# A change to a kernel

A Trainium2 kernel in raw Bass. Each change is traced through the code before it is run; then its result is given, and at the end why.

## The inputs

From the reference program:

~~~python
kernel_name = 'mk_perceiver_d1_seqx_r2_522e7c'
~~~

The reference program's inputs, by name, type and shape:

~~~text
x: float32 [1, 256, 512]
ctx_1024: float32 [1, 25088, 512]
L0_xattn_Wq: float32 [512, 512]
L0_xattn_Wk: float32 [512, 512]
L0_xattn_Wv: float32 [512, 512]
L0_xattn_gq: float32 [32]
L0_xattn_bq: float32 [32]
L0_xattn_gk: float32 [32]
L0_xattn_bk: float32 [32]
L0_xattn_Wp: float32 [512, 512]
L0_xattn_bp: float32 [512]
L0_attn_qkv_w: float32 [512, 1536]
L0_attn_qkv_b: float32 [1536]
L0_attn_out_w: float32 [512, 512]
L0_attn_out_b: float32 [512]
L0_ffn_ln_g: float32 [512]
L0_ffn_ln_b: float32 [512]
L0_ffn_router_w: float32 [512, 8]
L0_ffn_up_W: float32 [8, 512, 2048]
L0_ffn_up_b: float32 [8, 2048]
L0_ffn_down_W: float32 [8, 2048, 512]
L0_ffn_down_b: float32 [8, 512]
L0_ffn_spec0_W: float32 [2, 2048, 2048]
L0_ffn_spec0_b: float32 [2, 2048]
L0_ffn_ln0_g: float32 [2, 2048]
L0_ffn_ln0_b: float32 [2, 2048]
L0_ffn_spec1a_W: float32 [2, 2048, 1024]
L0_ffn_spec1a_b: float32 [2, 1024]
L0_ffn_spec1b_W: float32 [2, 1024, 2048]
L0_ffn_spec1b_b: float32 [2, 2048]
L0_ffn_ln1_g: float32 [2, 2048]
L0_ffn_ln1_b: float32 [2, 2048]
L0_ffn_spec2_W: float32 [2, 2048, 2048]
L0_ffn_spec2_b: float32 [2, 2048]
~~~

## The kernel

This version passes the check below. Parts that the changes do not touch are left out, as marked.

~~~python
from contextlib import ExitStack
import concourse.bass as bass
from concourse import mybir
TOK, C, H, D = 256, 512, 16, 32
NK = 25088
P = 128
TT, CT = TOK // P, C // P
KT = NK // P
HG = P // D
NG = H // HG
F, E, HALVES = 2048, 8, 2
FT = F // P
UNROLL = 4
CHUNK = 2048
WR = 4
RAW = 2
LAYERS = [
    ("up0", "gelu", 4, "xn", "h1", 0, False),
    ("spec0", "norm", 16, "h1", "pre", 0, True),
    ("up1", "gelu", 4, "xn", "h1", 1, False),
    ("spec1a", "gelu", 16, "h1", "h2", 1, False),
    ("spec1b", "norm", 8, "h2", "pre", 1, True),
# ... lines 23 to 30 left out
OUT_TILES = {"up0": 16, "up1": 16, "up2": 16, "up3": 16, "spec0": 16, "spec1a": 8, "spec1b": 16,
             "spec2": 16, "down0": 0, "down1": 0, "down2": 0, "down3": 0}
NORMS = ["spec0", "spec1b"]
NORM_OUT = {"spec0": "h1", "spec1b": "h2"}
STEPS = {
# ... lines 36 to 40 left out
NORM_AFTER = {layer: norm for (layer, _), (step, norm) in STEPS.items() if step == "apply"}
def layer_chunks(name, kt):
    return (E // HALVES) if name.startswith("down") else OUT_TILES[name] * kt * P // CHUNK
ROOT_STEPS = 4
ROOT_OPS = 3 + 3 * ROOT_STEPS
CHUNKS = {n: layer_chunks(n, kt) for n, _, kt, *_ in LAYERS}
CHUNKS_HALF = sum(CHUNKS.values())
TILES_HALF = sum(OUT_TILES.values())
EARLY = {n: max(0, OUT_TILES[n] - CHUNKS[n]) for n in CHUNKS}
EARLY_HALF = sum(EARLY.values())
CHUNK_BASE, FILL_BASE, EARLY_BASE, STAGE_BASE, GATED_BASE = {}, {}, {}, {}, {}
# ... lines 52 to 62 left out
GATED_HALF = _gated
SOURCE = {"spec0": "up0", "spec1a": "up1", "spec1b": "spec1a", "spec2": "up2",
          "down0": "spec0", "down1": "spec1b", "down2": "spec2", "down3": "up3"}
COLS, BIAS_COLS = {}, 0
# ... lines 67 to 70 left out
BIAS = {"up0": ("up_b", 0), "up1": ("up_b", 1), "up2": ("up_b", 2), "up3": ("up_b", 3),
        "spec0": ("spec0_b", 0), "spec1a": ("spec1a_b", 0), "spec1b": ("spec1b_b", 0),
        "spec2": ("spec2_b", 0)}
def perceiver_block(nc, a, out, NKT=KT):
    f32, f32r = mybir.dt.float32, mybir.dt.float32r
    ALU, ACT, AX = mybir.AluOpType, mybir.ActivationFunctionType, mybir.AxisListType.X
    nq = (NKT - 4) // UNROLL
    life = ExitStack()
    with life:
        def sb(name, shape, dt=f32, scope=life):
            return scope.enter_context(nc.sbuf_tensor(name, shape, dt))
        def ps(name, shape, scope):
            return scope.enter_context(nc.psum_tensor(name, shape, f32))
        def sem(name):
            return life.enter_context(nc.semaphore(name))
        named = {}
        def once(name):
            if name not in named:
                named[name] = sem(name)
            return named[name]
        setup = ExitStack()
        wq = sb("wq", [P, CT, C], f32, setup)
        wk = sb("wk_rows", [P, CT, C], f32, setup)
        wv = sb("wv", [P, CT, C], f32, setup)
        centre = sb("centre", [P, P], f32, setup)
        head_vecs = sb("head_vecs", [P, 4, D], f32, setup)
        x_t = sb("x_t", [P, CT, TOK], f32, setup)
        big = [sb(f"setup_big{i}", [P, TT, C], f32, setup) for i in range(2)]
        q_parts = sb("q_parts", [P, TT, H, 4, D], f32, setup)
        setup.close()
        w_hi = [sb(f"w_hi{i}", [P, CHUNK], f32r) for i in range(WR)]
        w_lo = [sb(f"w_lo{i}", [P, CHUNK], f32r) for i in range(WR)]
        w_raw = [sb(f"w_raw{i}", [P, CHUNK]) for i in range(RAW)]
        x = sb("x_rows", [P, TT, C])
        xn = sb("x_norm", [P, TT, C])
        ident = sb("ident", [P, P])
        neg_half = sb("neg_half", [P, 1])
        stat = sb("stat", [P, 4, 32])
        attn = ExitStack()
        raw = [sb(f"ctx_raw{i}", [P, CT, P], f32, attn) for i in range(4)]
        ctx_hi = [sb(f"ctx_hi{i}", [P, CT, P], f32r, attn) for i in range(2)]
        ctx_lo = [sb(f"ctx_lo{i}", [P, CT, P], f32r, attn) for i in range(2)]
        wk_hi = sb("wk_hi", [P, CT, C], f32r, attn)
        wk_lo = sb("wk_lo", [P, CT, C], f32r, attn)
        wv_hi = sb("wv_hi", [P, CT, C], f32r, attn)
        wv_lo = sb("wv_lo", [P, CT, C], f32r, attn)
        q4 = sb("q4", [P, H, TOK], f32r, attn)
        k_sq = sb("k_sq", [P, H, D], f32, attn)
        k_var = sb("k_var", [P, 3, H], f32, attn)
        k_eps = sb("k_eps", [P, 1], f32, attn)
        k_n = sb("k_n", [P, H, D - 1], f32, attn)
        k_hl = [sb(f"k_hl{i}", [P, H, 4, D], f32r, attn) for i in range(2)]
        kT = [sb(f"kT{g}", [P, HG * P], f32r, attn) for g in range(NG)]
        v_sb = [sb(f"v_sb{i}", [P, C], f32, attn) for i in range(2)]
        probs = [sb(f"probs{g}", [P, HG, TOK], f32, attn) for g in range(NG)]
        zeros = sb("zeros", [P, C], f32, attn)
        ident_r = sb("ident_r", [P, P], f32r, attn)
        psum_a = ExitStack()
        o_ps = ps("o_ps", [P, NG, TOK], psum_a)
        kv_ps = ps("kv_ps", [P, 2, C], psum_a)
        s_ps = ps("s_ps", [P, HG, TOK], psum_a)
        t_ps = ps("t_ps", [P, 2, HG * P], psum_a)
        psum_a.close()
        attn.close()
        mid = ExitStack()
        o_t = sb("o_t", [P, NG, TOK], f32, mid)
        wp = sb("wp", [P, CT, C], f32, mid)
        qkv_w = sb("qkv_w", [P, CT, 3 * C], f32, mid)
        qkv = sb("qkv", [P, TT, 3 * C], f32, mid)
        rows = sb("bias_rows", [P, 5, C], f32, mid)
        out_w = sb("out_w", [P, CT, C], f32, mid)
        qk_min = sb("qk_min", [P, TT, 2 * C], f32, mid)
        qk_max = sb("qk_max", [P, TT, 2 * C], f32, mid)
        v_one = sb("v_one", [P, TT, H, D + 1], f32, mid)
        qk_t = sb("qk_t", [P, 2, NG, TOK], f32, mid)
        mid_t = sb("mid_t", [P, CT, TOK], f32, mid)
        causal = sb("causal", [P, TOK + P], f32, mid)
        masked = [sb(f"masked{i}", [P, TOK + P], f32, mid) for i in range(4)]
        mid_a = sb("mid_a", [P, TT, C], f32, mid)
        mid_b = sb("mid_b", [P, TT, C], f32, mid)
        mid.close()
        psum_m = ExitStack()
        pm = ps("pm", [P, 4, 512], psum_m)
        po = ps("po", [P, 4, 512], psum_m)
        psum_m.close()
        ffn = ExitStack()
        hid = {n: (sb(f"{n}_hi", [P, FT, TOK], f32r, ffn), sb(f"{n}_lo", [P, FT, TOK], f32r, ffn))
               for n in ("h1", "h2")}
        pre = sb("pre", [P, FT, TOK], f32, ffn)
        stage = [sb(f"stage{i}", [P, TOK], f32, ffn) for i in range(4)]
        sq = [sb(f"sq{i}", [P, 4, TOK], f32, ffn) for i in range(2)]
        hid["xn"] = (sb("xn_hi", [P, CT, TOK], f32r, ffn), sb("xn_lo", [P, CT, TOK], f32r, ffn))
        gate = sb("gate", [P, E, TOK], f32, ffn)
        gate_t = sb("gate_t", [E, TOK], f32, ffn)
        down_b = sb("down_b", [E, C], f32, ffn)
        mean_w = sb("mean_w", [P, P], f32, ffn)
        moment = sb("moment", [P, 4, TOK], f32, ffn)
        sums = sb("sums", [P, 5, TOK], f32, ffn)
        vec = sb("bias_cols", [P, BIAS_COLS], f32, ffn)
        router_w = sb("router_w", [P, CT, E], f32, ffn)
        rt = sb("router_tmp", [P, 8, TT, E], f32, ffn)
        lower = sb("lower", [P, E, E], f32, ffn)
        psum_f = ExitStack()
        y_ps = ps("y_ps", [P, TT, C], psum_f)
        f_ps = ps("f_ps", [P, 4, 512], psum_f)
        m_ps = ps("m_ps", [P, 2, 512], psum_f)
        psum_f.close()
        ffn.close()
        def as_rows(t):
            return t.rearrange("p a b -> p (a b)").rearrange("p (t c) -> p t c", t=TT)
        nx_t, nx, r_b = pre[:, 0:CT], as_rows(pre[:, 8:12]), as_rows(pre[:, 12:16])
        cmp = [pre[:, 4 + i, 0:TT * E * E].rearrange("p (t e f) -> p t e f", t=TT, e=E) for i in range(2)]
        lnv, r_a = as_rows(sq[0][:]), as_rows(sq[1][:])
        raw_in = [sem(f"raw_in{i}") for i in range(4)]
        ctx_hi_made, ctx_lo_made = sem("ctx_hi_made"), sem("ctx_lo_made")
        k_made, v_made = sem("k_made"), sem("v_made")
        k_sq_made, k_sum_made = sem("k_sq_made"), sem("k_sum_made")
        k_var_made, k_dev_made = sem("k_var_made"), sem("k_dev_made")
        k_normed, k_hi_made, k_split = sem("k_normed"), sem("k_hi_made"), sem("k_split")
        t_made, kt_made = sem("t_made"), sem("kt_made")
        s_made, probs_made, av_made = sem("s_made"), sem("probs_made"), sem("av_made")
        v_copied = sem("v_copied")
        w_in = [sem(f"w_in{i}") for i in range(RAW)]
        w_hi_made, w_lo_made, w_used = sem("w_hi_made"), sem("w_lo_made"), sem("w_used")
        f_made = sem("f_made")
        f_read = sem("f_read")
        gated = sem("gated")
        h_hi_made, h_made = sem("h_hi_made"), sem("h_made")
        pre_summed, mean_made = sem("pre_summed"), sem("mean_made")
        mean_copied, centred = sem("mean_copied"), sem("centred")
        sq_made, sq_summed, var_made = sem("sq_made"), sem("sq_summed"), sem("var_made")
        root_step, scaled = sem("root_step"), sem("scaled")
        applied = sem("applied")
        done = sem("done")
        def wait(eng, s, v):
            if not isinstance(v, int) or v > 0:
                eng.wait_ge(s, v)
        def n_of(it, r, per=1, more=0):
            if isinstance(it, int):
                return per * (4 * it + r) + more
            return it * (4 * per) + (per * r + more)
        def is_first(it, r, t):
            return isinstance(it, int) and 4 * it + r == t
        def at(half, per_half, q, per_q, more):
            v = half * per_half + more
            return v if isinstance(q, int) and q == 0 else v + q * per_q
        def one(t, i):
            return t[:, i] if isinstance(i, int) else t[:, bass.ds(i, 1)].rearrange("p o t -> p (o t)")
        def per_row(ap2, n):
            return ap2.unsqueeze(2).to_broadcast([ap2.shape[0], ap2.shape[1], n])
        def repeat(ap2, n):
            return ap2.unsqueeze(1).to_broadcast([ap2.shape[0], n, ap2.shape[1]])
        def quads(eng, name, kt):
            n = layer_chunks(name, kt) // 4
            if n <= 2:
                yield from range(n)
            else:
                with eng.Fori(0, n) as q:
                    yield q
        block = life.enter_context(nc.Block())
        @block.sync
        def _(sp):
            for name, dst in (("x", x), ("wq", wq), ("wk", wk), ("wv", wv), ("head_vecs", head_vecs)):
                sp.dma_start(dst[:], a[name]).then_inc(once(name + "_in"), 16)
            def load_ctx(it, r):
                wait(sp, ctx_lo_made, n_of(it, r, 1, -3))
                t = n_of(it, r)
                tile = a["ctx"][t] if isinstance(t, int) else \
                    a["ctx"][bass.ds(t, 1)].rearrange("o p n -> (o p) n")
                sp.dma_start(raw[r][:].rearrange("p a b -> p (a b)"), tile).then_inc(raw_in[r], 16)
# ... lines 241 to 244 left out
            with sp.Fori(1, NKT // 4) as it:
                for r in range(4):
                    load_ctx(it, r)
            sp.wait_ge(av_made, NG * (NKT + 1))
            for name, dst in (("wp", wp), ("bias_rows", rows), ("qkv_w", qkv_w), ("out_w", out_w)):
                sp.dma_start(dst[:], a[name]).then_inc(once(name + "_in"), 16)
# ... lines 251 to 260 left out
            sp.dma_start(out, x[:]).then_inc(done, 16)
            sp.wait_ge(done, 16)
        @block.gpsimd
        def _(pool):
            g = nc.gpsimd
            own, count = sem("pool_own"), [0]
            def link(ins):
                count[0] += 1
                ins.then_inc(own, 1)
                pool.wait_ge(own, count[0])
            def deviations(n, tag):
                pool.wait_ge(once(tag + "_var"), 1)
                g.tensor_tensor(stat[:, 2, 0:n], stat[:, 3, 0:n], neg_half[:].to_broadcast([P, n]),
                                ALU.pow).then_inc(once(tag + "_dev"), 1)
            link(g.memset(neg_half[:], -0.5))
            link(g.memset(k_eps[:], 1e-5))
            link(g.memset(ident[:], 0.0))
            link(g.affine_select(out=ident[:], in_=ident[:], compare_op=ALU.not_equal, fill=1.0,
                                 base=0, pattern=[[-1, P]], channel_multiplier=1))
            c3 = centre[:].rearrange("p (b d) -> p b d", b=HG)
            link(g.memset(centre[:], -1.0 / D))
            link(g.affine_select(out=c3, in_=c3, compare_op=ALU.is_ge, fill=0.0, base=0,
                                 pattern=[[-D, HG], [0, D]], channel_multiplier=1))
            link(g.affine_select(out=c3, in_=c3, compare_op=ALU.is_ge, fill=0.0, base=D - 1,
                                 pattern=[[D, HG], [0, D]], channel_multiplier=-1))
            g.tensor_tensor(centre[:], centre[:], ident[:], ALU.add).then_inc(once("consts"), 1)
            for i in range(2):
                link(g.memset(k_hl[i][:].bitcast(f32), 0.0))
                link(g.memset(k_hl[i][:, :, 0:3:2, D - 1:D].bitcast(f32), 1.0))
            g.memset(zeros[:], 0.0).then_inc(once("zeros_made"), 1)
            deviations(TT, "x")
            deviations(TT * H, "q")
            def low_part(it, r):
                pool.wait_ge(ctx_hi_made, n_of(it, r, 1, 1))
                wait(pool, v_made, n_of(it, r, 1, -1))
                g.tensor_tensor(ctx_lo[r % 2][:], raw[r % 4][:], ctx_hi[r % 2][:].bitcast(f32),
                                ALU.subtract).then_inc(ctx_lo_made, 1)
            def deviation(it, r):
                pool.wait_ge(k_sum_made, n_of(it, r, 1, 1))
                g.tensor_tensor(k_var[:, 1], k_var[:, 0], k_eps[:].to_broadcast([P, H]), ALU.add)\
                    .then_inc(k_var_made, 1)
                pool.wait_ge(k_var_made, n_of(it, r, 1, 1))
                wait(pool, k_normed, n_of(it, r))
                g.tensor_tensor(k_var[:, 2], k_var[:, 1], neg_half[:].to_broadcast([P, H]), ALU.pow)\
                    .then_inc(k_dev_made, 1)
            def step(it, r, last=False):
                if not last:
                    low_part(it, r + 1)
                deviation(it, r)
            low_part(0, 0)
            step(0, 0)
            step(0, 1)
            with pool.Fori(0, nq) as it:
                for r in range(2, 6):
                    step(it, r)
            step(nq, 2)
            step(nq, 3, last=True)
            pool.wait_ge(once("attention_done"), 1)
            link(g.memset(causal[:], 1.0))
# ... lines 320 to 332 left out
            deviations(TT, "nx")
            pool.sem_inc(h_made, 4)
            def low_tiles(half, dst, base):
                def make(q):
                    for i in range(4):
                        pool.wait_ge(h_hi_made, at(half, TILES_HALF, q, 4, base + i + 1))
                        hi, lo = (one(t, q * 4 + i) for t in hid[dst])
                        g.tensor_tensor(lo, stage[i][:], hi.bitcast(f32), ALU.subtract)\
                            .then_inc(h_made, 1)
                return make
            with pool.Fori(0, HALVES) as half:
                for name, kind, kt, src, dst, e, last in LAYERS:
                    if kind == "gelu":
                        make = low_tiles(half, dst, STAGE_BASE[name])
                        with pool.Fori(0, OUT_TILES[name] // 4) as q:
                            make(q)
                    if name in NORM_AFTER:
                        norm = NORM_AFTER[name]
                        make = low_tiles(half, NORM_OUT[norm], STAGE_BASE[norm])
                        with pool.Fori(0, FT // 4) as q:
                            make(q)
        @block.scalar
        def _(act):
            s = nc.scalar
            def sigmoid(it, r, grp):
                act.wait_ge(s_made, n_of(it, r, NG, grp + 1))
                act.wait_ge(av_made, n_of(it, r, NG, grp + 1))
                s.activation(probs[grp][:], s_ps[:], ACT.Sigmoid).then_inc(probs_made, 1)
            def square(it, r):
                act.wait_ge(k_made, n_of(it, r, 1, 1))
                wait(act, k_sum_made, n_of(it, r))
                s.activation(k_sq[:].rearrange("p h d -> p (h d)"), kv_ps[:, 0], ACT.Square,
                             scale=float(D) ** -0.5).then_inc(k_sq_made, 1)
            def step(it, r, keys=True):
                if not (is_first(it, r, 0) or is_first(it, r, 1)):
                    sigmoid(it, r - 2, 2)
                if keys:
                    square(it, r)
                if not (is_first(it, r, 0) or is_first(it, r, 1)):
                    sigmoid(it, r - 2, 3)
                if not is_first(it, r, 0):
                    sigmoid(it, r - 1, 0)
                    sigmoid(it, r - 1, 1)
            step(0, 0)
            step(0, 1)
            with act.Fori(0, nq) as it:
                for r in range(2, 6):
                    step(it, r)
            step(nq, 2)
            step(nq, 3)
            step(nq, 4, keys=False)
            sigmoid(nq, 3, 2)
            sigmoid(nq, 3, 3)
            act.wait_ge(once("qk_min_made"), 1)
            s.activation(qk_min[:], qk_min[:], ACT.Exp).then_inc(once("qk_exp"), 1)
            act.wait_ge(once("logits_less_max"), 1)
            s.activation(rt[:, 1], rt[:, 0], ACT.Exp).then_inc(once("router_exp"), 1)
            act.sem_inc(f_read, 4)
            act.wait_ge(once("bias_cols_in"), 16)
            def high(half, q, base, i):
                act.wait_ge(w_in[i % RAW], at(half, 8 * CHUNKS_HALF, q, 32, 8 * base + 16 * (i // 2 + 1)))
                act.wait_ge(w_used, at(half, CHUNKS_HALF, q, 4, base + i + 1))
                s.activation(w_hi[i][:], w_raw[i % RAW][:], ACT.Copy).then_inc(w_hi_made, 1)
            def column(key, half, q, per_q, more):
                first, per = COLS[key]
                i = at(half, per, q, per_q, first + more)
                return vec[:, i:i + 1] if isinstance(i, int) else vec[:, bass.ds(i, 1)]
            with act.Fori(0, HALVES) as half:
                for i in range(4):
                    high(half, 0, 0, i)
                for name, kind, kt, src, dst, e, last in LAYERS:
                    if kind == "down" and name == LAYERS[-1][0]:
                        continue
                    per = OUT_TILES[name] // layer_chunks(name, kt)
                    for q in quads(act, name, kt):
                        for i in range(4):
                            for j in range(per):
                                n = i * per + j
                                slot = n % 4
                                if j < per - 1:
                                    act.wait_ge(f_made, at(half, EARLY_HALF, q, 4 * (per - 1),
                                                           EARLY_BASE[name] + i * (per - 1) + j + 1))
                                else:
                                    act.wait_ge(w_used, at(half, CHUNKS_HALF, q, 4,
                                                           CHUNK_BASE[name] + i + 1 + 4))
                                bias = column(BIAS[name][0], half, q, 4 * per, BIAS[name][1] * FT + n)
                                if kind == "gelu":
                                    act.wait_ge(h_made, at(half, TILES_HALF, q, 4 * per,
                                                           STAGE_BASE[name] + n + 1))
                                    s.activation(stage[slot][:], f_ps[:, slot, 0:TOK], ACT.Gelu,
# ... lines 423 to 428 left out
                    if step == "squares":
                        k0 = NORMS.index(norm)
                        for k in range(4):
                            act.wait_ge(centred, half * 8 + (4 * k0 + k + 1))
                            if k >= 2:
                                act.wait_ge(sq_summed, half * 8 + (4 * k0 + k - 1))
                            s.activation(sq[k % 2][:], pre[:, 4 * k:4 * k + 4], ACT.Square)\
                                .then_inc(sq_made, 1)
                    if step == "apply":
                        k0 = NORMS.index(norm)
                        with act.Fori(0, 4) as q:
                            act.wait_ge(scaled, at(half, 8, q, 1, 4 * k0 + 1))
                            for i in range(4):
                                act.wait_ge(h_made, at(half, TILES_HALF, q, 4, STAGE_BASE[norm] + i + 1))
                                s.activation(stage[i][:], one(pre, q * 4 + i),
                                             ACT.Gelu if k0 == 0 else ACT.Identity,
# ... lines 445 to 448 left out
        def _(dve):
            v = nc.vector
            own, count = sem("dve_own"), [0]
            def link(ins):
                count[0] += 1
                ins.then_inc(own, 1)
                dve.wait_ge(own, count[0])
                return ins
            def layernorm(dst, src, cen, sqr, eps, tag):
                n, w = dst.shape[1], dst.shape[2]
                link(v.tensor_reduce(stat[:, 1, 0:n], src, AX, ALU.add))
                link(v.tensor_scalar(stat[:, 0, 0:n], stat[:, 1, 0:n], 1.0 / w, None, ALU.mult))
                link(v.tensor_tensor(cen, src, per_row(stat[:, 0, 0:n], w), ALU.subtract))
                link(v.tensor_tensor(sqr, cen, cen, ALU.mult))
                link(v.tensor_reduce(stat[:, 1, 0:n], sqr, AX, ALU.add))
                v.tensor_scalar(stat[:, 3, 0:n], stat[:, 1, 0:n], 1.0 / w, eps, ALU.mult, ALU.add)\
                    .then_inc(once(tag + "_var"), 1)
                dve.wait_ge(once(tag + "_dev"), 1)
                link(v.tensor_tensor(dst, cen, per_row(stat[:, 2, 0:n], w), ALU.mult))
            dve.wait_ge(once("consts"), 1)
            link(v.tensor_copy(ident_r[:], ident[:]))
            dve.wait_ge(once("x_in"), 16)
            layernorm(xn[:], x[:], big[0][:], big[1][:], 1e-5, "x")
            dve.sem_inc(once("xn_made"), 1)
            dve.wait_ge(once("wv_in"), 16)
            link(v.tensor_copy(wv_hi[:], wv[:]))
            v.tensor_tensor(wv_lo[:], wv[:], wv_hi[:].bitcast(f32), ALU.subtract)\
                .then_inc(once("wv_split"), 1)
            dve.wait_ge(once("xn_turned"), 1)
            v.tensor_copy(x_t[:], s_ps[:]).then_inc(once("x_t_made"), 1)
            dve.wait_ge(once("wk_centred"), 1)
            for c in range(CT):
                wk_ps = (t_ps[:, c % 2] if c < 2 else
                         o_ps[:, 2 * (c % 2):2 * (c % 2) + 2].rearrange("p g t -> p (g t)"))
                link(v.tensor_copy(wk_hi[:, c], wk_ps))
                link(v.tensor_tensor(wk_lo[:, c], wk_ps, wk_hi[:, c].bitcast(f32), ALU.subtract))
            dve.sem_inc(once("wk_split"), 1)
            dve.wait_ge(once("q_made"), 1)
# ... lines 487 to 490 left out
            gq, bq, gk, bk = (repeat(head_vecs[:, i], TT * H) for i in range(4))
            link(v.tensor_tensor(qn, qn, gq, ALU.mult))
            link(v.tensor_tensor(qn, qn, bq, ALU.add))
            link(v.tensor_scalar(big[0][:], big[0][:], float(D) ** -0.5, None, ALU.mult))
            link(v.tensor_tensor(tmp, qn, bk, ALU.mult))
            link(v.tensor_reduce(stat[:, 0, 0:TT * H], tmp, AX, ALU.add))
            link(v.tensor_tensor(qn, qn, gk, ALU.mult))
            link(v.tensor_tensor(tmp[:, :, 0:D - 1], qn[:, :, 0:D - 1],
                                 qn[:, :, D - 1:D].to_broadcast([P, TT * H, D - 1]), ALU.subtract))
            link(v.tensor_copy(tmp[:, :, D - 1], stat[:, 0, 0:TT * H]))
            parts = q_parts[:].rearrange("p t h a d -> p (t h) a d")
            link(v.tensor_copy(parts[:, :, 0].bitcast(f32r), tmp))
            link(v.tensor_tensor(parts[:, :, 2], tmp, parts[:, :, 0], ALU.subtract))
            link(v.tensor_copy(parts[:, :, 1], parts[:, :, 0]))
            v.tensor_copy(parts[:, :, 3], parts[:, :, 2]).then_inc(once("q_split"), 1)
            for grp in range(NG):
                dve.wait_ge(once("q_turned"), grp + 1)
                v.tensor_copy(q4[:, HG * grp:HG * grp + HG], s_ps[:]).then_inc(once("q4_made"), 1)
            def high_part(it, r):
                if isinstance(it, int):
                    dve.wait_ge(raw_in[r % 4], 16 * (it + r // 4 + 1))
                else:
                    dve.wait_ge(raw_in[r % 4], it * 16 + 16 * (r // 4 + 1))
                wait(dve, v_made, n_of(it, r, 1, -1))
                v.tensor_copy(ctx_hi[r % 2][:], raw[r % 4][:]).then_inc(ctx_hi_made, 1)
            def copy_turned(it, r, grp):
                dve.wait_ge(t_made, n_of(it, r, NG, grp + 1))
                wait(dve, s_made, n_of(it, r, NG, grp - 3))
                v.tensor_copy(kT[grp][:], t_ps[:, grp % 2]).then_inc(kt_made, 1)
            def copy_values(it, r):
                dve.wait_ge(v_made, n_of(it, r, 1, 1))
                wait(dve, av_made, n_of(it, r, NG))
                v.tensor_copy(v_sb[r % 2][:], kv_ps[:, 1]).then_inc(v_copied, 1)
            def sum_squares(it, r):
                dve.wait_ge(k_sq_made, n_of(it, r, 1, 1))
                v.tensor_reduce(k_var[:, 0], k_sq[:], AX, ALU.add).then_inc(k_sum_made, 1)
            def normalise(it, r):
                dve.wait_ge(k_dev_made, n_of(it, r, 1, 1))
                keys = kv_ps[:, 0].rearrange("p (h d) -> p h d", h=H)[:, :, 0:D - 1]
                v.tensor_tensor(k_n[:], keys, per_row(k_var[:, 2], D - 1), ALU.mult)\
                    .then_inc(k_normed, 1)
            def split_keys(it, r):
                dve.wait_ge(k_normed, n_of(it, r, 1, 1))
                hi, lo = (k_hl[r % 2][:, :, i:i + 3:2, 0:D - 1] for i in range(2))
                twice = k_n[:].unsqueeze(2).to_broadcast([P, H, 2, D - 1])
                wait(dve, t_made, n_of(it, r, NG, -NG))
                v.tensor_copy(hi, twice).then_inc(k_hi_made, 1)
                dve.wait_ge(k_hi_made, n_of(it, r, 1, 1))
                v.tensor_tensor(lo, twice, hi.bitcast(f32), ALU.subtract).then_inc(k_split, 1)
            def step(it, r, keys=True, more=True):
                if not is_first(it, r, 0):
                    copy_values(it, r - 1)
                if more:
                    high_part(it, r + 1)
                if not (is_first(it, r, 0) or is_first(it, r, 1)):
                    copy_turned(it, r - 2, 3)
                if keys:
                    sum_squares(it, r)
                if not is_first(it, r, 0):
                    copy_turned(it, r - 1, 0)
                    copy_turned(it, r - 1, 1)
                if keys:
                    normalise(it, r)
                if not is_first(it, r, 0):
                    copy_turned(it, r - 1, 2)
                if keys:
                    split_keys(it, r)
            high_part(0, 0)
            step(0, 0)
            step(0, 1)
            with dve.Fori(0, nq) as it:
                for r in range(2, 6):
                    step(it, r)
            step(nq, 2)
            step(nq, 3, more=False)
            step(nq, 4, keys=False, more=False)
            copy_turned(nq, 3, 3)
            dve.wait_ge(av_made, NG * (NKT + 1))
            v.tensor_copy(o_t[:], o_ps[:]).then_inc(once("attention_done"), 1)
            dve.wait_ge(once("cross_made"), 1)
# ... lines 571 to 596 left out
            for h in range(H):
                dve.wait_ge(once("lin_scores"), h + 1)
                wait(dve, once("lin_used"), h - 3)
                v.tensor_tensor(masked[h % 4][:], pm[:, h % 4, 0:TOK + P], causal[:], ALU.mult)\
                    .then_inc(once("lin_masked"), 1)
# ... lines 602 to 627 left out
            link(v.tensor_copy(hid["xn"][0][:], nx_t))
            v.tensor_tensor(hid["xn"][1][:], nx_t, hid["xn"][0][:].bitcast(f32), ALU.subtract)\
                .then_inc(once("xn_split"), 1)
            dve.wait_ge(once("logits"), 1)
            lg = m_ps[:, 0, 0:TT * E].rearrange("p (t e) -> p t e", t=TT)
            link(v.tensor_reduce(rt[:, 2, :, 0], lg, AX, ALU.max))
            v.tensor_tensor(rt[:, 0], lg, per_row(rt[:, 2, :, 0], E), ALU.subtract)\
                .then_inc(once("logits_less_max"), 1)
            dve.wait_ge(once("router_exp"), 1)
# ... lines 637 to 662 left out
            def low(half, q, base, i):
                dve.wait_ge(w_hi_made, at(half, CHUNKS_HALF, q, 4, base + i + 1))
                v.tensor_tensor(w_lo[i][:], w_raw[i % RAW][:], w_hi[i][:].bitcast(f32), ALU.subtract)\
                    .then_inc(w_lo_made, 1)
            def high_tile(half, q, per_q, name, dst, e, last, n, gates_before):
                if name in NORMS:
                    dve.wait_ge(applied, at(half, 2 * FT, q, per_q, FT * e + n + 1))
                else:
                    dve.wait_ge(f_read, at(half, TILES_HALF, q, per_q, FILL_BASE[name] + n + 1 + 4))
                tile = stage[n % 4][:]
                if last:
                    v.tensor_tensor(tile, tile, one(gate, half * (E // 2) + e), ALU.mult)\
                        .then_inc(gated, 1)
                    dve.wait_ge(gated, at(half, GATED_HALF, q, per_q, gates_before + n + 1))
                v.tensor_copy(one(hid[dst][0], q * per_q + n), tile).then_inc(h_hi_made, 1)
            def free(half, dst, name):
                order = [l[0] for l in LAYERS]
                k = order.index(name)
                readers = [l[0] for l in LAYERS if l[3] == dst]
                before = [n for n in readers if order.index(n) <= k]
                if before:
                    end = CHUNK_BASE[before[-1]] + CHUNKS[before[-1]]
                else:
                    end = CHUNK_BASE[readers[-1]] + CHUNKS[readers[-1]]
                    dve.wait_ge(w_used, half * end + 4)
                    return
                dve.wait_ge(w_used, half * CHUNKS_HALF + (4 + end))
            def normalisation(half, what):
# ... lines 691 to 695 left out
                if step == "mean":
# ... lines 697 to 699 left out
                    for k in range(4):
                        part = pre[:, 4 * k:4 * k + 4]
                        v.tensor_tensor(part, part, repeat(moment[:, 0], 4), ALU.subtract)\
                            .then_inc(centred, 1)
                if step == "squares":
# ... lines 705 to 710 left out
                    def follow(ins):
                        done_before[0] += 1
                        ins.then_inc(root_step, 1)
                        dve.wait_ge(root_step, half * (2 * ROOT_OPS) + done_before[0])
# ... lines 715 to 763 left out
        def _(pe):
            t = nc.tensor
            def turn_rows(dst, src_rows):
                for i in range(TT):
                    for c in range(CT):
                        ins = t.transpose(dst(c, i), src_rows[:, i, c * P:(c + 1) * P], ident[:])
                return ins
            pe.wait_ge(once("consts"), 1)
            pe.wait_ge(once("wk_in"), 16)
            for c in range(CT):
                for b in range(CT):
                    dst = (t_ps[:, c % 2, b * P:(b + 1) * P] if c < 2 else
                           o_ps[:, 2 * (c % 2) + b // 2, (b % 2) * P:(b % 2 + 1) * P])
                    ins = t.matmul(dst, wk[:, b, c * P:(c + 1) * P], centre[:], start=True, stop=True)
            ins.then_inc(once("wk_centred"), 1)
            pe.wait_ge(once("xn_made"), 1)
            turn_rows(lambda c, i: s_ps[:, c, i * P:(i + 1) * P], xn).then_inc(once("xn_turned"), 1)
            pe.wait_ge(once("x_t_made"), 1)
            pe.wait_ge(once("wq_in"), 16)
# ... lines 783 to 787 left out
            pe.wait_ge(once("q_split"), 1)
            for grp in range(NG):
                wait(pe, once("q4_made"), grp)
                for h in range(HG):
                    for i in range(TT):
                        ins = t.transpose(s_ps[:, h, i * P:(i + 1) * P],
                                          q_parts[:, i, HG * grp + h].rearrange("p a d -> p (a d)"),
                                          ident[:])
                ins.then_inc(once("q_turned"), 1)
            pe.wait_ge(once("zeros_made"), 1)
            pe.wait_ge(once("wk_split"), 1)
            for i in range(2):
                ins = t.matmul(o_ps[:, 2 * i:2 * i + 2].rearrange("p g t -> p (g t)"), zeros[:, 0:P],
                               zeros[:], start=True, stop=True)
            ins.then_inc(av_made, NG)
            pe.wait_ge(once("wv_split"), 1)
            pe.wait_ge(once("q4_made"), NG)
            def project(it, r, which, c, n):
                hi, lo = ((wk_hi, wk_lo), (wv_hi, wv_lo))[which]
                left, right = ((ctx_hi, hi), (ctx_lo, hi), (ctx_hi, lo))[n]
                ins = t.matmul(kv_ps[:, which], left[r % 2][:, c], right[:, c],
                               start=(c == 0 and n == 0), stop=(c == CT - 1 and n == 2))
                if c == CT - 1 and n == 2:
                    ins.then_inc((k_made, v_made)[which], 1)
            def projection(it, r, first, last):
                for m in range(first, last):
                    if m == 0:
                        pe.wait_ge(ctx_lo_made, n_of(it, r, 1, 1))
                        wait(pe, k_normed, n_of(it, r))
                    if m == 12:
                        wait(pe, v_copied, n_of(it, r))
                    project(it, r, m // 12, m % 12 // 3, m % 3)
            def turn_keys(it, r, grp):
                if grp == 0:
                    pe.wait_ge(k_split, n_of(it, r, 1, 1))
                wait(pe, kt_made, n_of(it, r, NG, grp - 1))
                for h in range(HG):
                    parts = k_hl[r % 2][:, HG * grp + h].rearrange("p a d -> p (a d)")
                    ins = t.matmul(t_ps[:, grp % 2, h * P:(h + 1) * P], parts, ident_r[:],
                                   start=True, stop=True)
                ins.then_inc(t_made, 1)
            def scores(it, r, grp):
                pe.wait_ge(kt_made, n_of(it, r, NG, grp + 1))
                wait(pe, probs_made, n_of(it, r, NG, grp))
                for h in range(HG):
                    ins = t.matmul(s_ps[:, h], kT[grp][:, h * P:(h + 1) * P], q4[:, HG * grp + h],
                                   start=True, stop=True)
                ins.then_inc(s_made, 1)
            def attend(it, r, grp):
                pe.wait_ge(probs_made, n_of(it, r, NG, grp + 1))
                pe.wait_ge(v_copied, n_of(it, r, 1, 1))
                for h in range(HG):
                    ins = t.matmul(o_ps[D * h:D * h + D, grp], v_sb[r % 2][:, P * grp + D * h:P * grp + D * h + D],
                                   probs[grp][:, h], start=False, stop=False, skip_group_check=True)
                ins.then_inc(av_made, 1)
            SPLIT = (0, 10, 15, 20, 24)
            def step(it, r, project_it=True):
                for q in range(4):
                    a0, a1 = SPLIT[q], SPLIT[q + 1]
                    half_way = (a0 + a1 + 1) // 2
                    if project_it:
                        projection(it, r, a0, half_way)
                    if not too_early(it, r, q - 2):
                        scores(it, *group(r, q - 2))
                    if project_it:
                        projection(it, r, half_way, a1)
                    if not too_early(it, r, q - 1):
                        turn_keys(it, *group(r, q - 1))
                    if not too_early(it, r, q - 3):
                        attend(it, *group(r, q - 3))
            def group(r, q):
                return r - 1 + q // 4, q % 4
            def too_early(it, r, q):
                return isinstance(it, int) and 4 * it + r - 1 + q // 4 < 0
            projection(0, 0, 0, 24)
            step(0, 1)
            with pe.Fori(0, nq) as it:
                for r in range(2, 6):
                    step(it, r)
            step(nq, 2)
            step(nq, 3)
            step(nq, 4, project_it=False)
            turn_keys(nq, 3, 3)
            scores(nq, 3, 2)
            attend(nq, 3, 1)
            scores(nq, 3, 3)
            attend(nq, 3, 2)
            attend(nq, 3, 3)
            pe.wait_ge(once("attention_done"), 1)
            pe.wait_ge(once("wp_in"), 16)
# ... lines 878 to 887 left out
            for i in range(TT):
                wait(pe, once("qkv_copied"), i)
                for k in range(3):
                    for c in range(CT):
# ... lines 892 to 895 left out
            for k in range(2):
                for i in range(TT):
                    for grp in range(NG):
                        first = (grp % 2) * TOK + i * P
                        ins = t.transpose(pm[:, 2 * k + grp // 2, first:first + P],
                                          qk_max[:, i, k * C + grp * P:k * C + (grp + 1) * P], ident[:])
                ins.then_inc(once("qk_turned"), 1)
            def lin_scores(h):
                grp, first = h // HG, D * (h % HG)
                q, k = (qk_t[first:first + D, i, grp] for i in range(2))
                pe.wait_ge(once("qk_t_made"), 2)
                wait(pe, once("lin_masked"), h - 3)
                t.matmul(pm[:, h % 4, 0:TOK], k[:, 0:P], q, start=True, stop=True)
                t.matmul(pm[:, h % 4, TOK:TOK + P], k[:, P:TOK], q[:, P:TOK], start=True, stop=True)\
                    .then_inc(once("lin_scores"), 1)
            def lin_values(h):
                pe.wait_ge(once("lin_masked"), h + 1)
                m, first = masked[h % 4], (h % 8) * (D + 1)
                out_of = [po[:, 2 * i + h // 8, first:first + D + 1] for i in range(TT)]
                t.matmul(out_of[0], m[:, 0:P], v_one[:, 0, h], start=True, stop=True)
                t.matmul(out_of[1], m[:, P:TOK], v_one[:, 0, h], start=True, stop=False)
                t.matmul(out_of[1], m[:, TOK:TOK + P], v_one[:, 1, h], start=False, stop=True)\
                    .then_inc(once("lin_used"), 1)
# ... lines 919 to 949 left out
            for e in range(E):
                ins = t.matmul(f_ps[:, e // 2, (e % 2) * TOK:(e % 2 + 1) * TOK],
                               ident[0:E, e:e + 1].to_broadcast([E, P]), gate_t[:], start=True, stop=True)
                if e % 4 == 3:
                    ins.then_inc(once("gates_spread"), 1)
# ... lines 955 to 972 left out
            with pe.Fori(0, HALVES) as half:
                for name, kind, kt, src, dst, e, last in LAYERS:
# ... lines 975 to 978 left out
                    def source(k):
                        if src != "xn":
                            made = STAGE_BASE[SOURCE[name]] + k + 1 + 4
                            pe.wait_ge(h_made, half * TILES_HALF + made)
                    for q in quads(pe, name, kt):
                        for i in range(4):
                            pe.wait_ge(w_lo_made, at(half, CHUNKS_HALF, q, 4, CHUNK_BASE[name] + i + 1))
                            if kind == "down":
                                hi, lo = (w[i][:].rearrange("p (f n) -> p f n", f=4) for w in (w_hi, w_lo))
                                for j in range(4):
                                    source(4 * i + j)
                                    for tt in range(TT):
                                        rows_ = slice(tt * P, (tt + 1) * P)
                                        for l, w in ((s_hi, hi), (s_lo, hi), (s_hi, lo)):
                                            ins = t.matmul(y_ps[:, tt], l[:, 4 * i + j, rows_], w[:, j],
                                                           start=False, stop=False, skip_group_check=True)
                            for j in range(per):
                                n = i * per + j
                                slot = n % 4
                                pe.wait_ge(f_read, at(half, TILES_HALF, q, 4 * per, FILL_BASE[name] + n + 1))
                                hi, lo = (w[i][:].rearrange("p (k n) -> p k n", k=kt) for w in (w_hi, w_lo))
                                cols = slice(j * P, (j + 1) * P)
                                for k in range(kt):
                                    if i == 0 and j == 0:
                                        source(k)
                                    for m, (w, r) in enumerate(((hi, s_hi), (hi, s_lo), (lo, s_hi))):
                                        ins = t.matmul(f_ps[:, slot, 0:TOK], w[:, k, cols], r[:, k],
                                                       start=(k == 0 and m == 0),
# ... lines 1007 to 1015 left out
def kernel(**inputs):
# ... lines 1017 to 1022 left out
    def chunks(w):
        return w.reshape(-1, P, w.shape[1]).transpose(1, 0, 2)
    def stream(w, name):
        k, n = w.shape
        if name == "down":
            return w.reshape(E // HALVES, 4, P, n).transpose(0, 2, 1, 3).reshape(-1, P, CHUNK)
        kt = k // P
        return w.reshape(kt, P, -1, CHUNK // kt).transpose(2, 1, 0, 3).reshape(-1, P, CHUNK)
    def columns(v):
        return v.reshape(-1, P).T
# ... lines 1033 to 1065 left out
    given = {k: nc.dram_tensor(k + "_dram", v.shape, mybir.dt.from_np(v.dtype), kind="ExternalInput").ap()
             for k, v in arrays.items()}
    out = nc.dram_tensor("out_dram", (P, TT, C), mybir.dt.float32, kind="ExternalOutput").ap()
# ... lines 1069 to 1072 left out
~~~

## The check

Each version is built for the chip and then run in the instruction-level simulator with its race detector on. The run must end, and the outputs must be finite and agree with the reference within bounds. A version can fail by a data race, a semaphore race, a deadlock, NaN or inf, wrong values, a read of memory that it has not written, or a refusal by the build. The simulator fills memory that was never written with NaN and refuses most reads of bytes that still belong to an earlier tile. The race detector takes semaphore waits and drains, with what follows from them, as order. Queue order serves between TensorE's matmuls and transposes, except in the row-tile case below; on another engine it does not order a compute instruction's write after an earlier compute instruction's read, whatever the distance. It also counts as data races, when nothing orders them, two engines on one PSUM bank and 32-partition quadrant, reads included; two matmuls from different row tiles of one tiling mode into one bank and quadrant; and two Pool instructions in which different Q7 cores both read or both write the same 16 partitions, the cores being counted from each operand's start partition. A wait on an engine's compute instruction covers its earlier compute instructions. Most reads of SBUF or PSUM bytes last written under another tensor's name are refused, padding included.

## Change 1, to the kernel above

~~~diff
--- before.py
+++ after.py
@@ -119,8 +119,8 @@
         k_var = sb("k_var", [P, 3, H], f32, attn)
         k_eps = sb("k_eps", [P, 1], f32, attn)
         k_n = sb("k_n", [P, H, D - 1], f32, attn)
-        k_hl = [sb(f"k_hl{i}", [P, H, 4, D], f32r, attn) for i in range(2)]
-        kT = [sb(f"kT{g}", [P, HG * P], f32r, attn) for g in range(NG)]
+        k_hl = [sb(f"k_hl{i}", [P, H, 2, D], f32r, attn) for i in range(2)]
+        kT = [sb(f"kT{g}", [P, HG // 2, 2, P], f32r, attn) for g in range(NG)]
         v_sb = [sb(f"v_sb{i}", [P, C], f32, attn) for i in range(2)]
         probs = [sb(f"probs{g}", [P, HG, TOK], f32, attn) for g in range(NG)]
         zeros = sb("zeros", [P, C], f32, attn)
@@ -129,7 +129,7 @@
         o_ps = ps("o_ps", [P, NG, TOK], psum_a)
         kv_ps = ps("kv_ps", [P, 2, C], psum_a)
         s_ps = ps("s_ps", [P, HG, TOK], psum_a)
-        t_ps = ps("t_ps", [P, 2, HG * P], psum_a)
+        t_ps = ps("t_ps", [P, 2, C], psum_a)
         psum_a.close()
         attn.close()
         mid = ExitStack()
@@ -187,7 +187,8 @@
         k_sq_made, k_sum_made = sem("k_sq_made"), sem("k_sum_made")
         k_var_made, k_dev_made = sem("k_var_made"), sem("k_dev_made")
         k_normed, k_hi_made, k_split = sem("k_normed"), sem("k_hi_made"), sem("k_split")
-        t_made, kt_made = sem("t_made"), sem("kt_made")
+        t_made = sem("t_made")
+        kt_even_made, kt_odd_made = sem("kt_even_made"), sem("kt_odd_made")
         s_made, probs_made, av_made = sem("s_made"), sem("probs_made"), sem("av_made")
         v_copied = sem("v_copied")
         w_in = [sem(f"w_in{i}") for i in range(RAW)]
@@ -286,7 +287,7 @@
             g.tensor_tensor(centre[:], centre[:], ident[:], ALU.add).then_inc(once("consts"), 1)
             for i in range(2):
                 link(g.memset(k_hl[i][:].bitcast(f32), 0.0))
-                link(g.memset(k_hl[i][:, :, 0:3:2, D - 1:D].bitcast(f32), 1.0))
+                link(g.memset(k_hl[i][:, :, 0, D - 1:D].bitcast(f32), 1.0))
             g.memset(zeros[:], 0.0).then_inc(once("zeros_made"), 1)
             deviations(TT, "x")
             deviations(TT * H, "q")
@@ -358,6 +359,12 @@
                 act.wait_ge(s_made, n_of(it, r, NG, grp + 1))
                 act.wait_ge(av_made, n_of(it, r, NG, grp + 1))
                 s.activation(probs[grp][:], s_ps[:], ACT.Sigmoid).then_inc(probs_made, 1)
+            def copy_turned(it, r, grp):
+                act.wait_ge(t_made, n_of(it, r, NG, grp + 1))
+                wait(act, s_made, n_of(it, r, NG, grp - 3))
+                pairs = t_ps[:, grp % 2, 0:HG // 2 * P].rearrange("p (n k) -> p n k", n=HG // 2)
+                s.activation(kT[grp][0:P // 2, :, 1], pairs[P // 2:P], ACT.Copy).then_inc(kt_odd_made, 1)
+                s.activation(kT[grp][P // 2:P, :, 1], pairs[P // 2:P], ACT.Copy).then_inc(kt_odd_made, 1)
             def square(it, r):
                 act.wait_ge(k_made, n_of(it, r, 1, 1))
                 wait(act, k_sum_made, n_of(it, r))
@@ -369,10 +376,14 @@
                 if keys:
                     square(it, r)
                 if not (is_first(it, r, 0) or is_first(it, r, 1)):
+                    copy_turned(it, r - 2, 3)
                     sigmoid(it, r - 2, 3)
                 if not is_first(it, r, 0):
+                    copy_turned(it, r - 1, 0)
                     sigmoid(it, r - 1, 0)
+                    copy_turned(it, r - 1, 1)
                     sigmoid(it, r - 1, 1)
+                    copy_turned(it, r - 1, 2)
             step(0, 0)
             step(0, 1)
             with act.Fori(0, nq) as it:
@@ -382,6 +393,7 @@
             step(nq, 3)
             step(nq, 4, keys=False)
             sigmoid(nq, 3, 2)
+            copy_turned(nq, 3, 3)
             sigmoid(nq, 3, 3)
             act.wait_ge(once("qk_min_made"), 1)
             s.activation(qk_min[:], qk_min[:], ACT.Exp).then_inc(once("qk_exp"), 1)
@@ -516,7 +528,9 @@
             def copy_turned(it, r, grp):
                 dve.wait_ge(t_made, n_of(it, r, NG, grp + 1))
                 wait(dve, s_made, n_of(it, r, NG, grp - 3))
-                v.tensor_copy(kT[grp][:], t_ps[:, grp % 2]).then_inc(kt_made, 1)
+                pairs = t_ps[:, grp % 2, 0:HG // 2 * P].rearrange("p (n k) -> p n k", n=HG // 2)
+                v.tensor_copy(kT[grp][0:P // 2, :, 0], pairs[0:P // 2]).then_inc(kt_even_made, 1)
+                v.tensor_copy(kT[grp][P // 2:P, :, 0], pairs[0:P // 2]).then_inc(kt_even_made, 1)
             def copy_values(it, r):
                 dve.wait_ge(v_made, n_of(it, r, 1, 1))
                 wait(dve, av_made, n_of(it, r, NG))
@@ -531,12 +545,11 @@
                     .then_inc(k_normed, 1)
             def split_keys(it, r):
                 dve.wait_ge(k_normed, n_of(it, r, 1, 1))
-                hi, lo = (k_hl[r % 2][:, :, i:i + 3:2, 0:D - 1] for i in range(2))
-                twice = k_n[:].unsqueeze(2).to_broadcast([P, H, 2, D - 1])
+                hi, lo = (k_hl[r % 2][:, :, i, 0:D - 1] for i in range(2))
                 wait(dve, t_made, n_of(it, r, NG, -NG))
-                v.tensor_copy(hi, twice).then_inc(k_hi_made, 1)
+                v.tensor_copy(hi, k_n[:]).then_inc(k_hi_made, 1)
                 dve.wait_ge(k_hi_made, n_of(it, r, 1, 1))
-                v.tensor_tensor(lo, twice, hi.bitcast(f32), ALU.subtract).then_inc(k_split, 1)
+                v.tensor_tensor(lo, k_n[:], hi.bitcast(f32), ALU.subtract).then_inc(k_split, 1)
             def step(it, r, keys=True, more=True):
                 if not is_first(it, r, 0):
                     copy_values(it, r - 1)
@@ -820,17 +833,20 @@
             def turn_keys(it, r, grp):
                 if grp == 0:
                     pe.wait_ge(k_split, n_of(it, r, 1, 1))
-                wait(pe, kt_made, n_of(it, r, NG, grp - 1))
-                for h in range(HG):
-                    parts = k_hl[r % 2][:, HG * grp + h].rearrange("p a d -> p (a d)")
-                    ins = t.matmul(t_ps[:, grp % 2, h * P:(h + 1) * P], parts, ident_r[:],
+                wait(pe, kt_even_made, n_of(it, r, 2 * NG, 2 * (grp - 1)))
+                wait(pe, kt_odd_made, n_of(it, r, 2 * NG, 2 * (grp - 1)))
+                for n in range(HG // 2):
+                    h = HG * grp + 2 * n
+                    parts = k_hl[r % 2][:, h:h + 2].rearrange("p h a d -> p (h a d)")
+                    ins = t.matmul(t_ps[:, grp % 2, n * P:(n + 1) * P], parts, ident_r[:],
                                    start=True, stop=True)
                 ins.then_inc(t_made, 1)
             def scores(it, r, grp):
-                pe.wait_ge(kt_made, n_of(it, r, NG, grp + 1))
+                pe.wait_ge(kt_even_made, n_of(it, r, 2 * NG, 2 * (grp + 1)))
+                pe.wait_ge(kt_odd_made, n_of(it, r, 2 * NG, 2 * (grp + 1)))
                 wait(pe, probs_made, n_of(it, r, NG, grp))
                 for h in range(HG):
-                    ins = t.matmul(s_ps[:, h], kT[grp][:, h * P:(h + 1) * P], q4[:, HG * grp + h],
+                    ins = t.matmul(s_ps[:, h], kT[grp][:, h // 2, h % 2], q4[:, HG * grp + h],
                                    start=True, stop=True)
                 ins.then_inc(s_made, 1)
             def attend(it, r, grp):
~~~

### Trace

1. Hunks in order.
- `k_hl` goes from [P,16,4,32] to [P,16,2,32]. `kT` becomes [P,2,2,128], the same 512 words.
- `t_ps` goes from `HG * P` to `C` columns.
- `kt_made` is replaced by `kt_even_made` and `kt_odd_made`.
- The Pool memset of ones moves to part 0 only.
- ACT gains `copy_turned` (two activations) in `step` and in the tail.
- DVE `copy_turned` becomes two half-partition copies.
- `split_keys` writes hi and lo once each.
- PE `turn_keys` transposes two heads per matmul, and `scores` reads `kT[grp][:, h // 2, h % 2]`.

2. Sizes. `HG` = 128 // 32 = 4, so `HG * P` = 512 = `C`. `t_ps` still has two banks, and the setup use `t_ps[:, c % 2]` has the same shape. SBUF use shrinks by 2 × 4 KiB, and one semaphore is added. Attention buffers after `k_hl` move down 8 KiB. Do they now meet live setup tensors? Setup takes 8+8+8+0.5+0.5+4+8+16 = 53 KiB. `w_hi` and `w_lo` take 64 KiB over the same start, so attn begins past setup's end. The move does not reach them.

3. Layout. Are the four contraction blocks preserved? Previously hi sat at parts 0 and 2, lo at 1 and 3, and ones at 0 and 2 in column 31. Now `k_hl[r % 2][:, h:h + 2]` flattens to 128 columns: even hi, even lo, odd hi, odd lo. The matmul with `ident_r` puts them on PSUM partitions 0-31, 32-63, 64-95 and 96-127. DVE copies 0-63 to both halves of `kT[..., 0]`, giving hi, lo, hi, lo for the even head. ACT copies 64-127 to both halves of `kT[..., 1]`, the same for the odd head. `q_parts` is hi, hi, lo, lo, so all four products remain. The one in column 31 of part 0 is duplicated by the copy, and lo's column 31 stays 0 from the memset. The values agree.

4. Head indices. For grp 1, n 1: h = 4+2 = 6, and columns 128-255 hold heads 6 and 7. `scores` for h = 2 reads `kT[1][:, 1, 0]`, head 6, against `q4[:, 6]`; h = 3 reads `[:, 1, 1]`, head 7. These match.

5. Operand legality. `hi` is [P,16,31] and `k_n[:]` is [P,16,31]. `pairs` is [P,2,128], and each copy has 64 partitions starting at 0 or 64. Input and output starts may differ (64 to 0 on ACT, 0 to 64 on DVE); each is a quadrant start and the counts are equal. Each copy has one PSUM input, so the two-SBUF-input hang does not arise. Outputs are f32r in SBUF, the kind that ACT also produces with `w_hi`. The values were rounded in `k_hl`, so the copy keeps them. The flattened weight is 128 contiguous words.

6. Do ACT and DVE collide in a `t_ps` bank? Both may read bank grp % 2 at once. The Trainium skill's PSUM page makes the collision unit bank × 32-partition quadrant. DVE reads `pairs[0:P // 2]`, quadrants 0-1, twice. ACT reads `pairs[P // 2:P]`, quadrants 2-3, twice. The quadrants are disjoint.

7. PE against these reads. Let G = 4c + grp. `turn_keys` waits for both semaphores ≥ 8c + 2(grp-1) = 2(G-1), that is, both copies on both engines for groups 0 to G-2. G = 0 and G = 1 give -2 and 0, skipped by `wait`; there `wk_split` orders the setup readers. G = 2 waits for 2, so group 0 is fully copied. In the loop at it = 0, r = 2, q = 0 the group is (0,3): value 4, groups 0 and 1. A middle trip, it = 10, chunk 43, grp 2: 344 + 2 = 346 = 2·173, with G = 174. This closes the bank reuse.

8. `kT` reuse. Both copiers wait `s_made` ≥ G-3, covering scores of G-4, the previous user of `kT[grp]`. ACT's smallest loop value is (0,3): 0; next (1,0): 1. None is negative. `scores` waits for both semaphores ≥ 2(G+1), so all four quarter-writes have landed. Every byte of `kT` is written under its name. ACT and DVE write disjoint columns.

9. Semaphore races. `kt_even_made` is incremented by DVE only and `kt_odd_made` by ACT only, each in queue order. `t_made` gains a waiter but no incrementer.

10. Deadlock, step c. ACT order: sigmoid(c-2,2), square(c), copy(c-2,3), sigmoid(c-2,3), copy(c-1,0), sigmoid(c-1,0), copy(c-1,1), sigmoid(c-1,1), copy(c-1,2). PE order: scores(c-2,2), turn(c-2,3), attend(c-2,1), projection 10-12, scores(c-2,3), turn(c-1,0), attend(c-2,2), scores(c-1,0), turn(c-1,1), attend(c-2,3), scores(c-1,1), turn(c-1,2), attend(c-1,0).
- Does square(c) ahead of copy(c-2,3) close a cycle? `k_made` comes at m = 11, and half_way = (10+15+1)//2 = 13, so it precedes scores(c-2,3), the first user of that copy. No cycle.
- scores(c-2,2) needs copy(c-2,2), the last item of ACT step c-1.
- scores(c-1,0) needs ACT copy(c-1,0), placed before its sigmoid. It also needs DVE copy(c-1,0), after `sum_squares(c)`, which square(c) has fed.
- turn(c-1,1) needs copies through (c-2,3), and turn(c-1,2) needs copies through (c-1,0). All come earlier.

11. Ends. Steps c = 0 and 1 are static: `is_first` skips ACT copies for negative chunks, and c = 1 does (0,0), (0,1), (0,2). nq = 48, so the loop ends at chunk 193. The tail on ACT is sigmoid(195,2), copy(195,3), sigmoid(195,3). On PE it begins turn(195,3), scores(195,2), attend(195,1), scores(195,3). The last of these needs `kt_odd_made` ≥ 8·196 = 1568 = 2·784 copies, exactly what ACT makes. The counts finish.

12. `split_keys` hazards. `k_hl[r % 2]` is rewritten after `t_made` ≥ 4(c-1), so turns of chunk c-2 are complete. `k_n` is overwritten by `normalise(c)` after the subtraction of c-1 read it. DVE queue order alone would not serve. `copy_turned(c-1,0)` waited `t_made`, which PE raises after waiting `k_split` of c-1. It is ordered. The Pool memsets precede DVE's writes through `k_dev_made`.

13. Later reuse of the attn bytes by mid. ACT's last `kT` write precedes scores(195,3), hence attend and the full `av_made` that SP and DVE wait for. The DMAs in lines 251-260 are left out, and the diff does not touch them.

14. Weighing: no fault was found. The riskiest new access is ACT's read of `t_ps` beside DVE's in one bank. It is closed by the quadrant split `pairs[P // 2:P]` against `pairs[0:P // 2]`, and against PE by the two `wait(pe, kt_..._made, ...)` lines. The forecast is that the version passes, with residual risk in the partition-shifted copies.

Verdict before the run: it passes the check (chance of passing: 90 in 100).

### Result

The version passed the check.

## Why change 1 passed

A near version failed with a data race:

~~~text
PsumBankConflict: PSUM bank conflict (core 0): Activation READ(t_ps) and the earlier DVE READ(t_ps) both use PSUM bank 6, partitions 0-31, and nothing orders them: the earlier instruction is DVE instruction #52 and engine Activation is only synchronized with DVE instructions through #49.
Prior Instruction I-3158 : DVE TensorCopy wait:S[t_made]>=1 out=[dt.float32r@kT0_set:[[512, 64], [256, 2], [1, 128]]] in=[dt.float32@t_ps_set:[[1024, 64], [1, 256]]]  update:S[kt_made]++1
[cut]
~~~

From that version to this one (the hunks that bear on the fault; 5 others are left out):

~~~diff
--- before.py
+++ after.py
@@ -361,10 +360,10 @@
                 act.wait_ge(av_made, n_of(it, r, NG, grp + 1))
                 s.activation(probs[grp][:], s_ps[:], ACT.Sigmoid).then_inc(probs_made, 1)
-            def cross_turned(it, r, grp):
+            def copy_turned(it, r, grp):
                 act.wait_ge(t_made, n_of(it, r, NG, grp + 1))
                 wait(act, s_made, n_of(it, r, NG, grp - 3))
                 pairs = t_ps[:, grp % 2, 0:HG // 2 * P].rearrange("p (n k) -> p n k", n=HG // 2)
-                s.activation(kT[grp][P // 2:P, :, 0], pairs[0:P // 2], ACT.Copy).then_inc(kt_crossed, 1)
-                s.activation(kT[grp][0:P // 2, :, 1], pairs[P // 2:P], ACT.Copy).then_inc(kt_crossed, 1)
+                s.activation(kT[grp][0:P // 2, :, 1], pairs[P // 2:P], ACT.Copy).then_inc(kt_odd_made, 1)
+                s.activation(kT[grp][P // 2:P, :, 1], pairs[P // 2:P], ACT.Copy).then_inc(kt_odd_made, 1)
             def square(it, r):
                 act.wait_ge(k_made, n_of(it, r, 1, 1))
@@ -531,6 +530,6 @@
                 wait(dve, s_made, n_of(it, r, NG, grp - 3))
                 pairs = t_ps[:, grp % 2, 0:HG // 2 * P].rearrange("p (n k) -> p n k", n=HG // 2)
-                v.tensor_copy(kT[grp][0:P // 2, :, 0], pairs[0:P // 2]).then_inc(kt_made, 1)
-                v.tensor_copy(kT[grp][P // 2:P, :, 1], pairs[P // 2:P]).then_inc(kt_made, 1)
+                v.tensor_copy(kT[grp][0:P // 2, :, 0], pairs[0:P // 2]).then_inc(kt_even_made, 1)
+                v.tensor_copy(kT[grp][P // 2:P, :, 0], pairs[0:P // 2]).then_inc(kt_even_made, 1)
             def copy_values(it, r):
                 dve.wait_ge(v_made, n_of(it, r, 1, 1))
~~~

Two engines now read one `t_ps` bank at the same time. Both `copy_turned` functions wait only on `t_made` and `s_made`, so nothing orders ACT's reads against DVE's. What keeps them legal is the partition split: DVE takes `pairs[0:P // 2]` in both copies (partitions 0-63), and ACT takes `pairs[P // 2:P]` in both (64-127). The rule comes from the check and from the Trainium skill's PSUM page: engines conflict per bank and 32-partition quadrant, reads included.

The near version divided the work by crossing instead. DVE's first copy and ACT's `kT[grp][P // 2:P, :, 0]` copy both read `pairs[0:P // 2]`; ACT's other copy shared `pairs[P // 2:P]` with DVE's second. The message shows the first overlap: I-3158 waits `t_made>=1`, reads 64 partitions of `t_ps` and writes `kT0`, and an Activation read meets it in bank 6, partitions 0-31. The ACT instruction is cut from the print; it is likely the `pairs[0:P // 2]` activation, the only one that reads there.

PE stays out of the bank because `turn_keys` waits for `kt_even_made` and `kt_odd_made` at 2(G-1), which covers both engines' copies through group G-2. `scores` waits for 2(G+1) on each, so all parts of `kT` are written.

On a chip. No chip run of this version is shown, and a pass in the simulator leaves that open.

The trace in hindsight. The forecast was right. Step 6 decided it: it asked whether ACT and DVE collide in one bank and closed it with the disjoint quadrants, exactly where the near version failed. Steps 7 and 8 close PE's reuse of the bank and of `kT`; recounted, 8·43 + 2 = 346 = 2·173, and the last score wait is 8·195 + 8 = 1568. The result settles, for the check, the doubt left in step 14 about "the partition-shifted copies" (64 to 0 on ACT, 0 to 64 on DVE), and it agrees with the layout of step 3. Step 13 rested in part on left-out lines, and said so.

To carry over. When the copying of one PSUM tile is divided between ScalarE and VectorE with no wait between them, list the source partitions each engine reads and check that no bank and 32-partition quadrant appears on both sides; disjoint destinations do not help. Then check that the matmul that rewrites the bank waits for both engines' counts.
